# A change to a kernel

A Trainium2 kernel in Tile. Each change is traced through the code before it is run; then its result is given, and at the end why.

## The inputs

From the reference program:

~~~python
kernel_name = 'mk_prb_d1_jaxref_r8_6bbae1'
~~~

The reference program's inputs, by name, type and shape:

~~~text
L0_attn_x: float32 [32, 256, 128]
L0_attn_Wq: float32 [128, 128]
L0_attn_Wk: float32 [128, 128]
L0_attn_Wv: float32 [128, 128]
L0_attn_Wo: float32 [128, 128]
L0_ffn_ln1_w: float32 [128]
L0_ffn_ln1_b: float32 [128]
L0_ffn_in_proj_w: float32 [384, 128]
L0_ffn_in_proj_b: float32 [384]
L0_ffn_out_proj_w: float32 [128, 128]
L0_ffn_out_proj_b: float32 [128]
L0_ffn_ln2_w: float32 [128]
L0_ffn_ln2_b: float32 [128]
L0_ffn_router_w: float32 [8, 128]
L0_ffn_w1: float32 [8, 128, 256]
L0_ffn_w2: float32 [8, 256, 128]
~~~

## The kernel

This version passes the check below.

~~~python
import math
from contextlib import ExitStack
import numpy as np
import concourse.bass as bass
import concourse.tile as tile
from concourse import mybir
from concourse._compat import with_exitstack
from concourse.ap import dram_disjoint_views
F32 = mybir.dt.float32
BF16 = mybir.dt.bfloat16
I32 = mybir.dt.int32
AF = mybir.ActivationFunctionType
ALU = mybir.AluOpType
AX = mybir.AxisListType
PSUM = bass.MemoryType.PSUM
P = 128
NB = 32
SEQ = 256
NH, HD = 16, 8
NE, FF = 8, 256
NCHUNK = 16
NTILE = 64
BLK = 256
NBLK = 2 * NTILE * P // BLK + NE - 1
EPS = 1e-5
NEG = -1.0e30
C_ID = 0
C_HALF = C_ID + P
C_M4 = C_HALF + 2
C_CAUSAL = C_M4 + 4
C_IOTA = C_CAUSAL + 32
C_TRI = C_IOTA + NE
C_ONES = C_TRI + P
C_BLK = C_ONES + P
C_BEFORE = C_BLK + NBLK
C_CEN = C_BEFORE + NE * NE
C_ALL = C_CEN + P
def constants():
    c = np.zeros((P, C_ALL), np.float32)
    c[:, C_ID:C_ID + P] = np.eye(P)
    for n in range(NH):
        g, m = n // 2 % 2, n // 4 * 2 + n % 2
        for d in range(HD):
            o = C_CEN + 64 * g + 8 * m + d
            c[8 * n:8 * n + 8, o] -= 1.0 / HD
            c[8 * n + d, o] += 1.0
    p = np.arange(P)
    c[p, C_HALF + (p // 16) % 2] = 1.0
    c[p, C_M4 + (p // 8) % 4] = 1.0
    c[:, C_CAUSAL:C_CAUSAL + 32] = np.where(np.arange(32)[None, :] <= (p % 32)[:, None], 0.0, NEG)
    c[:, C_IOTA:C_IOTA + NE] = np.arange(NE) - NE
    c[:, C_TRI:C_TRI + P] = p[:, None] < p[None, :]
    c[:, C_ONES:C_ONES + P] = 1.0
    c[:, C_BLK:C_BLK + NBLK] = BLK * np.arange(NBLK)
    e = np.arange(NE)
    c[:, C_BEFORE:C_BEFORE + NE * NE] = (e[None, :] < e[:, None]).reshape(1, -1)
    return c
@with_exitstack
def block_kernel(
    ctx: ExitStack,
    tc: tile.TileContext,
    x: bass.AP,
    Wq: bass.AP,
    Wk: bass.AP,
    Wv: bass.AP,
    Wo: bass.AP,
    ln1_w: bass.AP,
    ln1_b: bass.AP,
    in_proj_w: bass.AP,
    in_proj_b: bass.AP,
    out_proj_w: bass.AP,
    out_proj_b: bass.AP,
    ln2_w: bass.AP,
    ln2_b: bass.AP,
    router_w: bass.AP,
    w1: bass.AP,
    w2: bass.AP,
    consts: bass.AP,
    out: bass.AP,
):
    nc = tc.nc
    ctx.enter_context(nc.allow_non_contiguous_dma(reason="vectors over partitions"))
    xv = x.rearrange("s (i k c) e -> i c s k e", c=4, k=4)
    cp = ctx.enter_context(tc.tile_pool(name="cp", bufs=1))
    cst = cp.tile([P, C_CEN], F32, name="cst")
    ident = cst[:, C_ID:C_ID + P]
    half = cst[:, C_HALF:C_HALF + 2]
    iota = cst[:, C_IOTA:C_IOTA + NE]
    znT = cp.tile([P, NCHUNK, 512], F32, name="znT")
    zx = cp.tile([P, NTILE, P], F32, name="zx")
    lg = cp.tile([P, NTILE, NE], F32, name="lg")
    dp = ctx.enter_context(tc.tile_pool(name="dp", bufs=1, space=bass.MemoryType.DRAM))
    resd = dp.tile([NB, SEQ, P], F32, name="resd")
    xsd = dp.tile([NBLK * BLK, P], F32, name="xsd")
    ysd = dp.tile([NBLK * BLK, P], F32, name="ysd")
    vald = dp.tile([NCHUNK, P, 4, 16 * (HD + 1)], F32, name="vald")
    posd = dp.tile([NB, SEQ, 2], I32, name="posd")
    gated = dp.tile([NB, SEQ, 2], F32, name="gated")
    xsd_views = dram_disjoint_views(xsd, 2 * NTILE)
    rnd = dp.tile([SEQ, NB], F32, name="rnd")
    rv = resd.rearrange("s (i k c) e -> i c s k e", c=4, k=4)
    vec = cp.tile([P, 7], F32, name="vec")
    bz = cp.tile([P, 3, 1], F32, name="bz")
    l1w, l1b, l2w, l2b = (vec[:, n:n + 1] for n in range(4))
    bq, bk, bv = (vec[:, n:n + 1] for n in range(4, 7))
    bout = cp.tile([P, P], F32, name="bout")
    identb = cp.tile([P, P], BF16, name="identb")
    causalb = cp.tile([P, 32], BF16, name="causalb")
    bk4 = cp.tile([P, 4], F32, name="bk4")
    mhalf = cp.tile([P, 4, 1], F32, name="mhalf")
    mvall = cp.tile([P, NTILE, 2], F32, name="mvall")
    rsall = cp.tile([P, NTILE, 1], F32, name="rsall")
    rall = cp.tile([P, NTILE], F32, name="rall")
    rpos = cp.tile([P, 2, 2, NB], F32, name="rpos")
    wqkv = cp.tile([P, 3, P], F32, name="wqkv")
    wo = cp.tile([P, P], F32, name="wo")
    inT = cp.tile([P, 2, P], F32, name="inT")
    inV = cp.tile([P, 5, 32], F32, name="inV")
    outX = cp.tile([P, P + NE], F32, name="outX")
    outT, rP = outX[:, 0:P], inV[:, 4, 0:NE]
    rT = cp.tile([P, NE], F32, name="rT")
    rows = cp.tile([P, 3, NE], F32, name="rows")
    bh = ctx.enter_context(tc.tile_pool(name="bh", bufs=2))
    axs = ExitStack()
    ax = axs.enter_context(tc.tile_pool(name="ax", bufs=7))
    def load(i):
        xt = ax.tile([P, 4, P], F32, tag="xt", name=f"xt{i}")
        for c in range(4):
            nc.sync.dma_start(xt[32 * c:32 * c + 32], xv[i, c])
        return xt
    pu = ctx.enter_context(tc.tile_pool(name="pu", bufs=4, space=PSUM))
    pw = ctx.enter_context(tc.tile_pool(name="pw", bufs=4, space=PSUM))
    def bank_u(shape, name):
        return pu.tile(shape, F32, tag="u", name=name)
    def bank_w(shape, name):
        return pw.tile(shape, F32, tag="w", name=name)
    late = znT[:, NCHUNK - 2:NCHUNK].rearrange("p i t -> p (i t)").rearrange("p (n m) -> p n m", m=P)
    ipw, opw, qkw, rw, bvs = late[:, 0:3], late[:, 3], late[:, 4:6], late[0:NE, 6], late[:, 7]
    qkT, ccen, l1bs = zx[:, NTILE - 2:NTILE], zx[:, NTILE - 3], zx[:, NTILE - 4]
    ipb, bT = zx[:, NTILE - 7:NTILE - 4], zx[:, NTILE - 8]
    def loads():
        xts[0] = load(0)
        for n, v in enumerate((ln1_w, ln1_b, ln2_w, ln2_b)):
            nc.scalar.dma_start(vec[:, n:n + 1], v.rearrange("(p o) -> p o", o=1))
        nc.scalar.dma_start(vec[:, 4:7], in_proj_b.rearrange("(t p) -> p t", p=P))
        nc.sync.dma_start(cst, consts[:, 0:C_CEN])
        nc.sync.dma_start(ipw, in_proj_w.rearrange("(t p) e -> p t e", p=P))
        nc.scalar.dma_start(opw, out_proj_w)
        nc.scalar.dma_start(l1bs, ln1_b.partition_broadcast(P))
        nc.scalar.dma_start(rw, router_w)
        nc.scalar.dma_start(bout, out_proj_b.partition_broadcast(P))
        xts[1] = load(1)
        nc.sync.dma_start(qkw[:, 0, :], Wq)
        nc.sync.dma_start(qkw[:, 1, :], Wk)
        xts[2] = load(2)
        nc.sync.dma_start(ccen, consts[:, C_CEN:C_ALL])
        nc.sync.dma_start(wqkv[:, 2, :], Wv)
        nc.sync.dma_start(wo, Wo)
    def set_in():
        pt = bank_u([P, 4, P], "pt0")
        for n in range(3):
            nc.tensor.transpose(pt[:, n, :], ipw[:, n, :], ident)
        nc.tensor.transpose(pt[:, 3, :], opw, ident)
        pr = bank_u([P, NE], "ptr")
        nc.tensor.transpose(pr, rw, ident[0:NE, 0:NE])
        nc.vector.tensor_scalar(inT, pt[:, 0:2, :], l1w, None, ALU.mult)
        nc.vector.memset(inV[:, 4, :], 0.0)
        nc.vector.tensor_scalar(
            inV[:, 0:4, :].rearrange("p j (g d) -> p j g d", g=4),
            pt[:, 2, :].rearrange("p (g j d) -> p j g d", j=4, g=4),
            l1w, None, ALU.mult,
        )
        nc.vector.tensor_copy(rT, pr)
        nc.vector.tensor_scalar(rP, rT, l2w, None, ALU.mult)
        nc.vector.tensor_tensor(ipb, ipw, l1bs.unsqueeze(1).to_broadcast([P, 3, P]), ALU.mult)
        nc.vector.tensor_reduce(bz, ipb, AX.X, ALU.add)
        nc.vector.tensor_tensor(vec[:, 4:7], vec[:, 4:7], bz.rearrange("p n o -> p (n o)"), ALU.add)
        nc.vector.tensor_scalar(bk4, cst[:, C_M4:C_M4 + 4], bk, None, ALU.mult)
        nc.vector.tensor_copy(outT, pt[:, 3, :])
        nc.vector.tensor_copy(bvs, bv.to_broadcast([P, P]))
        pbo = bank_u([P, P], "pbo")
        nc.tensor.matmul(pbo, bvs, outT, start=True, stop=True)
        nc.vector.tensor_tensor(bout, bout, pbo, ALU.add)
    def set_rest():
        pt = bank_w([P, 3, P], "pt1")
        nc.tensor.transpose(pt[:, 0, :], qkw[:, 0, :], ident)
        nc.tensor.transpose(pt[:, 1, :], qkw[:, 1, :], ident)
        nc.tensor.transpose(pt[:, 2, :], bout, ident)
        nc.vector.tensor_copy(qkT, pt[:, 0:2, :])
        nc.vector.tensor_copy(bT, pt[:, 2, :])
        nc.vector.tensor_copy(bvs, l2b.to_broadcast([P, P]))
        pb = bank_w([P, 2, P], "pqkw")
        for n in range(2):
            nc.tensor.matmul(pb[:, n, :], qkT[:, n, :], ccen, start=True, stop=True)
        nc.vector.tensor_copy(wqkv[:, 0:2, :], pb)
        pr = bank_w([P, 4, NE], "prr")
        nc.tensor.matmul(pr[:, 0, :], bT, rP, start=True, stop=True)
        nc.tensor.matmul(pr[:, 1, :], cst[:, C_ONES:C_ONES + P], rP, start=True, stop=True)
        nc.tensor.matmul(pr[:, 2, :], bvs, rT, start=True, stop=True)
        nc.tensor.matmul(pr[:, 3, :], opw, rP, start=True, stop=True)
        nc.vector.tensor_copy(rows, pr[:, 0:3, :])
        nc.vector.tensor_copy(outX[:, P:P + NE], pr[:, 3, :])
    NV, NQ = 3, 2
    vaugs = [bh.tile([P, 2, NH, 32], F32, tag=f"va{n}", name=f"va{n}", bufs=1) for n in range(NV)]
    mts = [bh.tile([P, 2, P], F32, tag=f"mt{n}", name=f"mt{n}", bufs=1) for n in range(2)]
    qkts = [bh.tile([P, 2, 2, 2, 8, 16], F32, tag=f"qk{n}", name=f"qk{n}", bufs=1) for n in range(NQ)]
    def set_second(n):
        if n < NV:
            va = vaugs[n]
            nc.gpsimd.memset(va, 0.0)
            for h in range(2):
                nc.gpsimd.memset(va.rearrange("p i (m h) d -> p (i m) h d", h=2)[:, :, h, 16 + h:17 + h], 1.0)
        if n < 2:
            nc.gpsimd.memset(mts[n], 0.0)
            nc.gpsimd.memset(qkts[n], 0.0)
            for ti in range(2):
                nc.gpsimd.memset(qkts[n][:, ti, 1].rearrange("p g m r -> p (g m) r")[:, :, 9:10], 1.0)
    apools = ExitStack()
    a1 = apools.enter_context(tc.tile_pool(name="a1", bufs=1))
    a2 = apools.enter_context(tc.tile_pool(name="a2", bufs=2))
    vs = [a1.tile([P, 4, 4, 4, HD + 1], F32, tag=f"v{n}", name=f"v{n}") for n in range(2)]
    vbs = [a1.tile([P, 4, 4, 16 * (HD + 1)], F32, tag=f"vb{n}", name=f"vb{n}") for n in range(2)]
    def set_values(n):
        nc.gpsimd.memset(vs[n].rearrange("p j k g d -> p (j k g) d")[:, :, HD:HD + 1], 1.0)
        nc.gpsimd.memset(vbs[n], 0.0)
    NZ = 32
    zero = a1.tile([P, 1, NBLK * BLK // NZ], F32, tag="zero", name="zero")
    xsz = xsd.rearrange("(p r) w -> p (r w)", p=P).rearrange("p (n w) -> p n w", n=NZ)
    def clear(n):
        nc.sync.dma_start(xsz[:, 3 * n:min(3 * n + 3, NZ)], zero.to_broadcast([P, min(3, NZ - 3 * n), NBLK * BLK // NZ]))
    xts, rss, nrm, r2s, mvs, zns, qTs, kbt, scs, prs, pTs, wps, os, oTs, x1s = ({} for _ in range(15))
    def stats(src, tag, i, bufs=2):
        st = a2.tile([P, 4, 6], F32, tag="st", name=f"st{tag}{i}")
        if tag == "c":
            mv, rs = mvall[:, 4 * i:4 * i + 4, :], rsall[:, 4 * i:4 * i + 4, :]
        else:
            mv = a2.tile([P, 4, 2], F32, tag="mv", name=f"mv{i}")
            rs = a2.tile([P, 4, 1], F32, tag="rs", name=f"rs{i}")
        for k in range(4):
            nc.vector.bn_stats(st[:, k, :], src[:, k, :])
            nc.vector.bn_aggr(mv[:, k, :], st[:, k, :])
        nc.gpsimd.tensor_scalar(rs, mv[:, :, 1:2], EPS, None, ALU.add)
        nc.gpsimd.tensor_tensor(rs, rs, mhalf, ALU.pow)
        return mv, rs
    def measure(i):
        mv, rs = stats(xts[i], "a", i)
        nb = a2.tile([P, 4, 1], F32, tag="nb", name=f"nb{i}")
        nc.gpsimd.tensor_tensor(nb, mv[:, :, 0:1], rs, ALU.mult)
        nc.gpsimd.tensor_scalar(nb, nb, -1.0, None, ALU.mult)
        r2 = a2.tile([P, 4, 1], F32, tag="r2", name=f"r2{i}")
        nc.gpsimd.tensor_tensor(r2, rs, rs, ALU.mult)
        nc.gpsimd.tensor_tensor(r2, r2, mv[:, :, 1:2], ALU.mult)
        nc.gpsimd.tensor_scalar(r2, r2, EPS, None, ALU.add)
        nc.gpsimd.tensor_tensor(r2, r2, mhalf, ALU.pow)
        r2s[i] = r2
        nrm[i] = rs, nb, r2
    def invert(i):
        nc.vector.reciprocal(rall[:, 4 * i:4 * i + 4], r2s.pop(i).rearrange("p k o -> p (k o)"))
    def tokens(i):
        return zx[:, 4 * i:4 * i + 4]
    def norms(i):
        rs, nb, r2 = nrm.pop(i)
        for k in range(4):
            nc.scalar.activation(
                tokens(i)[:, k, :], xts[i][:, k, :], AF.Identity, bias=nb[:, k, :], scale=rs[:, k, :]
            )
        zns[i] = a2.tile([P, 4, P], F32, tag="zn", name=f"zn{i}")
        nc.gpsimd.tensor_tensor(zns[i], tokens(i), r2.to_broadcast([P, 4, P]), ALU.mult)
    def transposed(src, tag, i):
        pt = bank_u([P, 4, P], f"pt{tag}{i}")
        for k in range(4):
            nc.tensor.transpose(pt[:, k, :], src[:, k, :], ident)
        return pt.rearrange("p k t -> p (k t)")
    def turn_in(i):
        nc.scalar.copy(znT[:, i, :], transposed(zns.pop(i), "b", i))
        nc.gpsimd.tensor_tensor(tokens(i), tokens(i), bout.unsqueeze(1).to_broadcast([P, 4, P]), ALU.add)
    def project_in(i):
        zT = znT[:, i, :]
        pk = bank_w([P, 512], f"pk{i}")
        nc.tensor.matmul(pk, inT[:, 1, :], zT, start=True, stop=True)
        kb = kbt[i] = a2.tile([P, 4, 512], F32, tag="kb", name=f"kb{i}")
        for j in range(4):
            m = cst[:, C_M4 + j:C_M4 + j + 1]
            nc.scalar.activation(kb[:, j, :], pk, AF.Identity, bias=bk4[:, j:j + 1], scale=m)
        pq = bank_u([P, 512], f"pq{i}")
        nc.tensor.matmul(pq, inT[:, 0, :], zT, start=True, stop=True)
        qTs[i] = a2.tile([P, 512], F32, tag="qT", name=f"qT{i}")
        nc.scalar.activation(qTs[i], pq, AF.Identity, bias=bq, scale=1.0)
        v = vs[i % 2]
        for h in range(2):
            pv = bank_u([P, 5, 2, 32], f"pv{i}_{h}")
            for k in range(2):
                o = (2 * h + k) * P
                nc.tensor.matmul(pv[:, :, k, :], zT[:, o:o + P], inV, start=True, stop=True)
            nc.scalar.copy(
                v[:, :, 2 * h:2 * h + 2].rearrange("p j k g d -> p j (k g) d")[:, :, :, 0:HD],
                pv[:, 0:4].rearrange("p j k (g d) -> p j (k g) d", d=HD),
            )
            t = slice(4 * i + 2 * h, 4 * i + 2 * h + 2)
            nc.vector.tensor_tensor(
                lg[:, t, :], pv[:, 4, :, 0:NE], rall[:, t].unsqueeze(2).to_broadcast([P, 2, NE]), ALU.mult
            )
        nc.sync.dma_start(vald[i], v.rearrange("p j k g d -> p j (k g d)"))
    def spread(i):
        for j in range(4):
            nc.sync.dma_start(
                vbs[i % 2][32 * j:32 * j + 32, j], vald[i].rearrange("(c t) j w -> j t c w", c=4)[j]
            )
    def scores(i):
        qT, kb = qTs.pop(i), kbt.pop(i)
        sc = scs[i] = [bank_w([P, 4, P], f"sc{i}_{g}") for g in range(4)]
        for g in range(4):
            nc.tensor.matmul(
                sc[g].rearrange("p k (j t) -> p (k j) t", t=32),
                identb,
                causalb.unsqueeze(1).to_broadcast([P, 16, 32]),
                start=True,
                stop=True,
            )
        for k in range(4):
            for g in range(4):
                r = 32 * g
                for c in range(4):
                    o = k * P + 32 * c
                    nc.tensor.matmul(
                        sc[g][32 * c:32 * c + 32, k, :],
                        qT[r:r + 32, o:o + 32],
                        kb[r:r + 32, :, o:o + 32],
                        start=False,
                        stop=True,
                        skip_group_check=True,
                    )
        prs[i] = [
            a2.tile([P, 2, 16, 32], F32, tag=f"pr{h}", name=f"pr{i}_{h}", bufs=1) for h in range(2)
        ]
    def lessened(i, g):
        s = scs[i][g].rearrange("p k (j t) -> p (k j) t", t=32)
        mx = a2.tile([P, 16, 1], F32, tag="mx", name=f"mx{i}_{g}")
        nc.vector.tensor_reduce(mx, s, AX.X, ALU.max)
        nc.vector.tensor_tensor(prs[i][g // 2][:, g % 2], s, mx.to_broadcast([P, 16, 32]), ALU.subtract)
    def exponents(i, h):
        nc.scalar.activation(prs[i][h], prs[i][h], AF.Exp, scale=1.0 / math.sqrt(HD))
    def turn_weights(i, g):
        pT = a2.tile([P, 512], F32, tag="pT", name=f"pT{i}_{g}", bufs=5)
        pr = prs[i][g // 2][:, g % 2].rearrange("p (k j) t -> p k (j t)", k=4)
        nc.scalar.copy(pT, transposed(pr, f"p{g}_", i))
        pTs[i, g] = pT
    def weigh(i, h):
        vb = vbs[i % 2].rearrange("p j c (k g d) -> p k c g j d", k=4, g=4)
        po = wps[i, h] = bank_u([P, 2, 4, 4, HD + 1], f"po{i}_{h}")
        for k in range(2):
            for g in range(4):
                for c in range(4):
                    o = (2 * h + k) * P + 32 * c
                    nc.tensor.matmul(
                        po[32 * c:32 * c + 32, k, g],
                        pTs[i, g][:, o:o + 32],
                        vb[:, 2 * h + k, c, g],
                        start=True,
                        stop=True,
                    )
        if h == 1:
            for g in range(4):
                del pTs[i, g]
    def divide(i, h):
        if h == 0:
            os[i] = a2.tile([P, 4, P], F32, tag="o", name=f"o{i}", bufs=1)
        ov = os[i].rearrange("p (h k) (a d) -> p h (k a) d", h=2, d=HD)
        pf = wps.pop((i, h)).rearrange("p k g j d -> p (k g j) d")
        den = a2.tile([P, 32, 1], F32, tag="den", name=f"aden{i}_{h}")
        nc.vector.reciprocal(den, pf[:, :, HD:HD + 1])
        nc.vector.tensor_tensor(ov[:, h], pf[:, :, 0:HD], den.to_broadcast([P, 32, HD]), ALU.mult)
    def turn_out(i):
        oTs[i] = a2.tile([P, 512], F32, tag="oT", name=f"oT{i}", bufs=1)
        nc.scalar.copy(oTs[i], transposed(os.pop(i), "o", i))
    def project_out(i):
        oT = oTs.pop(i)
        x1 = x1s[i] = a2.tile([P, 4, P], F32, tag="x1", name=f"x1{i}")
        for h in range(2):
            px = bank_w([P, 2, P + NE], f"px{i}_{h}")
            for k in range(2):
                o = (2 * h + k) * P
                nc.tensor.matmul(px[:, k, :], oT[:, o:o + P], outX, start=True, stop=True)
            nc.vector.tensor_tensor(
                x1[:, 2 * h:2 * h + 2, :], px[:, :, 0:P], tokens(i)[:, 2 * h:2 * h + 2, :], ALU.add
            )
            l = lg[:, 4 * i + 2 * h:4 * i + 2 * h + 2, :]
            nc.vector.tensor_tensor(l, l, px[:, :, P:P + NE], ALU.add)
        mvs[i], rss[i] = stats(x1, "c", i)
        xt = xts.pop(i)
        nc.gpsimd.tensor_tensor(xt, xt, x1, ALU.add)
        for c in range(4):
            nc.sync.dma_start(rv[i, c], xt[32 * c:32 * c + 32])
    def normalise(i, eng, ks):
        x1, mv, rs = x1s[i], mvs[i], rss[i]
        for k in ks:
            eng.tensor_scalar(
                tokens(i)[:, k, :], x1[:, k, :], mv[:, k, 0:1], rs[:, k, :], ALU.subtract, ALU.mult
            )
    def scale_back():
        pr = bank_u([NTILE, P], "pra")
        nc.tensor.transpose(pr, rall, ident)
        ra = a1.tile([NTILE, P], F32, tag="ra", name="ra")
        nc.vector.tensor_copy(ra, pr)
        nc.sync.dma_start(rnd.rearrange("(n c) s -> n (c s)", c=4), ra)
        nc.sync.dma_start(rpos[:, 0], rnd.rearrange("(i t) s -> t i s", t=P))
        nc.vector.tensor_scalar(rpos[:, 1], rpos[:, 0], 1.0 / math.sqrt(HD - 1), None, ALU.mult)
    def chunk(i):
        return 0 <= i < NCHUNK
    def first_rounds():
        loads()
        nc.vector.memset(mhalf, -0.5)
        measure(0)
        nc.gpsimd.tensor_copy(identb, ident)
        nc.gpsimd.tensor_copy(causalb, cst[:, C_CAUSAL:C_CAUSAL + 32])
        norms(0)
        set_in()
        invert(0)
        measure(1)
        set_values(0)
        for i in range(-2, NCHUNK):
            if chunk(i + 5):
                xts[i + 5] = load(i + 5)
            if 0 <= i < (NZ + 2) // 3:
                clear(i)
            if chunk(i + 2):
                turn_in(i + 2)
            if chunk(i - 1):
                weigh(i - 1, 1)
            if chunk(i):
                lessened(i, 2)
            if chunk(i - 1):
                divide(i - 1, 1)
            if chunk(i):
                lessened(i, 3)
                turn_weights(i, 0)
                turn_weights(i, 1)
                exponents(i, 1)
            if chunk(i - 1):
                turn_out(i - 1)
            if chunk(i + 1):
                spread(i + 1)
            if chunk(i + 2):
                project_in(i + 2)
            if i == NCHUNK - 1:
                gather(0)
                gather(1)
                project(0, 0)
                project_rest(0, 0)
            if chunk(i - 1):
                project_out(i - 1)
            if chunk(i):
                turn_weights(i, 2)
                turn_weights(i, 3)
            if i == -2:
                set_rest()
                set_values(1)
                nc.gpsimd.memset(zero, 0.0)
            if 3 <= i < 3 + NV:
                set_second(i - 3)
            if chunk(i + 3):
                norms(i + 3)
            if chunk(i + 3):
                invert(i + 3)
            if chunk(i + 4):
                measure(i + 4)
            if i == NCHUNK - 1:
                project(0, 1)
                project_rest(0, 1)
            if chunk(i - 1):
                normalise(i - 1, nc.gpsimd, (0, 1))
            if chunk(i + 1):
                scores(i + 1)
            if chunk(i + 1):
                lessened(i + 1, 0)
                lessened(i + 1, 1)
                exponents(i + 1, 0)
            if chunk(i):
                weigh(i, 0)
            if i == NCHUNK - 1:
                turn_qk(0)
            if chunk(i):
                divide(i, 0)
            if chunk(i - 1):
                normalise(i - 1, nc.vector, (2, 3))
            if i == NCHUNK - 3:
                scale_back()
    def last_rounds():
        n = NCHUNK - 1
        weigh(n, 1)
        divide(n, 1)
        yield turn_out(n)
        yield project_out(n)
        yield normalise(n, nc.vector, range(4))
    xs_all = znT.rearrange("p i (b s) -> p (i b) s", s=NB)
    NU = 2 * NB
    pps = {}
    xs, ot, qas, kas, exs, pos, oas, res = {}, {}, {}, {}, {}, {}, {}, {}
    def gather(s):
        xs[s] = bh.tile([P, SEQ], F32, tag="xs", name=f"xs{s}", bufs=2)
        nc.scalar.copy(xs[s], xs_all[:, :, s])
    def fetch_residual(s):
        res[s] = b2.tile([P, 2, P], F32, tag="res", name=f"res{s}", bufs=NB // 2 + 4)
        nc.sync.dma_start(res[s], resd[s].rearrange("(i t) e -> t i e", t=P))
    def project(s, ti):
        pp = bank_w([P, 3, P], f"pp{s}_{ti}")
        nc.tensor.matmul(
            pp.rearrange("p n m -> p (n m)"), xs[s][:, ti * P:(ti + 1) * P],
            wqkv.rearrange("p n m -> p (n m)"), start=True, stop=True,
        )
        sq = bh.tile([P, 32, HD], F32, tag="sq", name=f"sq{s}_{ti}", bufs=1)
        pqk = pp[:, 0:2].rearrange("p n (a d) -> p (n a) d", d=HD)
        nc.scalar.activation(sq, pqk, AF.Square, scale=rpos[:, 1, ti, s:s + 1])
        qk = qkts[s % NQ][:, ti].rearrange("p n g m r -> p (n g m) r")
        nc.scalar.activation(qk[:, :, 0:HD], pqk, AF.Identity, scale=rpos[:, 0, ti, s:s + 1])
        pps[s, ti] = pp, sq
    def project_rest(s, ti):
        pp, sq = pps.pop((s, ti))
        vo = vaugs[s % NV][:, ti].rearrange("p (m h) d -> p m h d", h=2)
        pi = pp[:, 2].rearrange("p (m h d) -> p m h d", h=2, d=HD)
        r = rpos[:, 0, ti, s:s + 1]
        nc.scalar.activation(vo[:, :, 0, 0:8], pi[:, :, 0], AF.Identity, scale=r)
        qk = qkts[s % NQ][:, ti].rearrange("p n g m r -> p (n g m) r")
        nc.vector.tensor_reduce(qk[:, :, HD:HD + 1], sq, AX.X, ALU.add)
        nc.vector.tensor_scalar(vo[:, :, 1, 8:16], pi[:, :, 1], r, None, ALU.mult)
    def turn_qk(u):
        s, g = divmod(u, 2)
        pp = bank_w([P, 2, 2, P], f"pqk{u}")
        for n in range(2):
            for ti in range(2):
                nc.tensor.transpose(
                    pp[:, n, ti, :], qkts[s % NQ][:, ti, n, g].rearrange("p m r -> p (m r)"), ident
                )
        pp = pp.rearrange("p n t m -> p n (t m)")
        qas[u] = qa = bh.tile([P, SEQ], F32, tag="qa", name=f"qa{u}", bufs=4)
        nc.scalar.copy(qa, pp[:, 0, :])
        kas[u] = ka = bh.tile([P, 2, SEQ], F32, tag="ka", name=f"ka{u}", bufs=4)
        nc.scalar.activation(ka[:, 1, :], pp[:, 1, :], AF.Identity, scale=half[:, 1:2])
        nc.vector.tensor_scalar(ka[:, 0, :], pp[:, 1, :], half[:, 0:1], None, ALU.mult)
    def scores_of(t):
        sm, sT = [], []
        for x in range(2 if t >= 0 else 4 if t % 4 == 2 and t < -2 else 2 if t == -2 else 0):
            if t + LEAD + x < 8 * NU:
                y = t + LEAD + x
                sm.append((y, (bank_w if x < 2 else bank_u)([P, 2, SEQ], f"sm{y}")))
        for x in range(2):
            if 0 <= t + x < 8 * NU:
                y = t + x
                sT.append((y, bank_u([P, 2, SEQ], f"sT{y}")))
        for i in range(2):
            for y, sc in sm:
                u, h, r = y // 8, y // 4 % 2, 32 * (y % 4)
                nc.tensor.matmul(
                    sc[:, i, :], qas[u][r:r + 32, i * P:(i + 1) * P], kas[u][r:r + 32, h, :],
                    start=True, stop=True,
                )
            for y, sc in sT:
                u, h, r = y // 8, y // 4 % 2, 32 * (y % 4)
                nc.tensor.matmul(
                    sc[:, i, :], kas[u][r:r + 32, h, i * P:(i + 1) * P], qas[u][r:r + 32, :],
                    start=True, stop=True,
                )
        for y, sc in sm:
            o = 32 * (y % 4) + 16 * (y // 4 % 2) + 9
            nc.vector.tensor_reduce(mts[y // 8 % 2][:, :, o:o + 1], sc, AX.X, ALU.max, negate=True)
        for y, sc in sT:
            exs[y] = b2.tile([P, 2, SEQ], F32, tag="ex", name=f"ex{y}", bufs=10)
            nc.scalar.activation(exs[y], sc, AF.Exp, scale=1.0 / HD)
    def weigh_head(u, h):
        s, g = divmod(u, 2)
        if h == 0:
            pos[u] = bank_u([P, SEQ], f"pav{u}")
        for ti in range(2):
            for j in range(4):
                nc.tensor.matmul(
                    pos[u][32 * j:32 * j + 32, :],
                    vaugs[s % NV][:, ti, 4 * j + 2 * g + h, :],
                    exs[8 * u + 4 * h + j][:, ti, :],
                    start=(h == 0 and ti == 0),
                    stop=(h == 1 and ti == 1),
                )
        if h == 1:
            oas[u] = b2.tile([P, SEQ], F32, tag="oa", name=f"oa{u}")
            nc.scalar.copy(oas[u], pos.pop(u))
    def divide_lessen(u):
        old, new = 0 <= u < NU, 0 <= u + 2 < NU
        pt = bank_u([P, 4, P], f"pt{u}")
        if old:
            oa = oas.pop(u)
            for si in range(2):
                nc.tensor.transpose(pt[:, si, :], oa[:, si * P:(si + 1) * P], ident)
        if new:
            for si in range(2):
                nc.tensor.transpose(pt[:, 2 + si, :], mts[u % 2][:, si, :], ident)
        if old:
            s, g = divmod(u, 2)
            ptv = pt[:, 0:2].rearrange("p i (j r) -> p (i j) r", r=32)
            den = b2.tile([P, 8, 2], F32, tag="den", name=f"den{u}")
            nc.vector.reciprocal(den, ptv[:, :, 16:18])
            if g == 0:
                ot[s] = b2.tile([P, 2, P], F32, tag="ot", name=f"ot{s}")
            nc.vector.tensor_tensor(
                ot[s].rearrange("p i (j g h d) -> p (i j) g h d", g=2, h=2, d=HD)[:, :, g],
                ptv[:, :, 0:16].rearrange("p a (h d) -> p a h d", d=HD),
                den.unsqueeze(3).to_broadcast([P, 8, 2, HD]),
                ALU.mult,
            )
        if new:
            nc.vector.tensor_tensor(
                qas[u + 2], qas[u + 2], pt[:, 2:4].rearrange("p i s -> p (i s)"), ALU.add
            )
    def turn(s):
        pt = bank_u([P, 2, P], f"po{s}")
        o = ot.pop(s)
        for si in range(2):
            nc.tensor.transpose(pt[:, si, :], o[:, si, :], ident)
        oT = b2.tile([P, SEQ], F32, tag="oT", name=f"boT{s}")
        nc.vector.tensor_copy(oT, pt.rearrange("p i s -> p (i s)"))
        return oT
    def close(s, oT):
        py = bank_u([P, 2, P], f"py{s}")
        for i in range(2):
            nc.tensor.matmul(py[:, i, :], oT[:, i * P:(i + 1) * P], wo, start=True, stop=True)
        nc.vector.tensor_tensor(res[s], res[s], py, ALU.add)
        part(s)
    gt = {}
    def r_tile(name, *shape, dt=F32):
        pool = r1 if name in ("gates", "posi", "posb", "gateb", "ebi") else rt
        gt[name] = pool.tile([P, *shape], dt, tag=name, name=name)
        return gt[name]
    all8 = [P, NTILE, NE]
    io = iota.unsqueeze(1).to_broadcast(all8)
    def over8(ap):
        return ap.to_broadcast(all8)
    def first_max(src, m, oh):
        t = gt["t"]
        yield nc.vector.tensor_reduce(m, src, AX.X, ALU.max)
        yield nc.vector.tensor_tensor(t, src, over8(m), ALU.is_equal)
        yield nc.vector.tensor_tensor(t, t, io, ALU.mult)
        yield nc.vector.tensor_reduce(gt["m"], t, AX.X, ALU.min)
        yield nc.vector.tensor_tensor(oh, io, over8(gt["m"]), ALU.is_equal)
    def route():
        m = r_tile("m", NTILE, 1)
        t = r_tile("t", NTILE, NE)
        gates = r_tile("gates", NTILE, 2)
        oh1, oh2 = r_tile("oh1", NTILE, NE), r_tile("oh2", NTILE, NE)
        yield nc.gpsimd.tensor_tensor(
            t, mvall[:, :, 0:1].to_broadcast(all8), rows[:, 1:2, :].to_broadcast(all8), ALU.mult
        )
        yield nc.gpsimd.tensor_tensor(lg, lg, t, ALU.subtract)
        yield nc.gpsimd.tensor_tensor(lg, lg, rows[:, 0:1, :].to_broadcast(all8), ALU.add)
        yield nc.gpsimd.tensor_tensor(lg, lg, rsall.to_broadcast(all8), ALU.mult)
        yield nc.gpsimd.tensor_tensor(lg, lg, rows[:, 2:3, :].to_broadcast(all8), ALU.add)
        yield nc.vector.tensor_reduce(m, lg, AX.X, ALU.max)
        yield nc.vector.tensor_tensor(lg, lg, over8(m), ALU.subtract)
        yield nc.scalar.activation(lg, lg, AF.Exp)
        yield nc.vector.tensor_reduce(m, lg, AX.X, ALU.add)
        yield nc.vector.reciprocal(m, m)
        yield nc.vector.tensor_tensor(lg, lg, over8(m), ALU.mult)
        yield from first_max(lg, gates[:, :, 0:1], oh1)
        yield nc.vector.scalar_tensor_tensor(lg, oh1, -2.0, lg, ALU.mult, ALU.add)
        yield from first_max(lg, gates[:, :, 1:2], oh2)
        a, b = r_tile("cnt0", NTILE, NE), r_tile("cnt1", NTILE, NE)
        yield nc.vector.tensor_tensor(a, oh1, oh2, ALU.add)
        d = 1
        while d < NTILE:
            yield nc.vector.tensor_tensor(b[:, d:], a[:, d:], a[:, 0:NTILE - d], ALU.add)
            yield nc.gpsimd.tensor_copy(b[:, 0:d], a[:, 0:d])
            a, b = b, a
            d *= 2
        pc = bank_w([P, 2, NE], "pc")
        nc.tensor.matmul(pc[:, 0, :], cst[:, C_TRI:C_TRI + P], a[:, NTILE - 1, :], start=True, stop=True)
        nc.tensor.matmul(pc[:, 1, :], cst[:, C_ONES:C_ONES + P], a[:, NTILE - 1, :], start=True, stop=True)
        n8 = r_tile("n8", 2, NE)
        yield nc.vector.tensor_copy(n8, pc)
        cmp1 = r_tile("cmp1", NE, NBLK)
        blks = cst[:, C_BLK:C_BLK + NBLK]
        yield nc.vector.tensor_tensor(
            cmp1,
            n8[:, 1, :].unsqueeze(2).to_broadcast([P, NE, NBLK]),
            blks.unsqueeze(1).to_broadcast([P, NE, NBLK]),
            ALU.is_gt,
        )
        nb = r_tile("nb", NE, 1)
        yield nc.vector.tensor_reduce(nb, cmp1, AX.X, ALU.add)
        yield nc.vector.tensor_scalar(nb, nb, float(BLK), None, ALU.mult)
        cmp2 = r_tile("cmp2", NE, NE)
        before = cst[:, C_BEFORE:C_BEFORE + NE * NE].rearrange("p (a b) -> p a b", b=NE)
        yield nc.vector.tensor_tensor(
            cmp2, before, nb.rearrange("p e o -> p o e").to_broadcast([P, NE, NE]), ALU.mult
        )
        base = r_tile("base", NE, 1)
        yield nc.vector.tensor_reduce(base, cmp2, AX.X, ALU.add)
        yield nc.vector.tensor_tensor(nb, base, nb, ALU.add)
        yield nc.vector.tensor_tensor(
            cmp1.rearrange("p e n -> p (e n)").rearrange("p (n e) -> p n e", e=NE),
            blks.unsqueeze(2).to_broadcast([P, NBLK, NE]),
            nb.rearrange("p e o -> p o e").to_broadcast([P, NBLK, NE]),
            ALU.is_ge,
        )
        eb = r_tile("eb", NBLK, 1)
        yield nc.vector.tensor_reduce(
            eb, cmp1.rearrange("p e n -> p (e n)").rearrange("p (n e) -> p n e", e=NE), AX.X, ALU.add
        )
        ebi = r_tile("ebi", NBLK, 1, dt=I32)
        yield nc.vector.tensor_scalar(ebi, eb, float(NE - 1), None, ALU.min)
        yield nc.vector.tensor_tensor(
            n8[:, 0, :], n8[:, 0, :], base.rearrange("p e o -> p (e o)"), ALU.add
        )
        yield nc.vector.tensor_scalar(n8[:, 0, :], n8[:, 0, :], -1.0, None, ALU.add)
        yield nc.vector.tensor_tensor(a, a, n8[:, 0:1, :].to_broadcast(all8), ALU.add)
        posi = r_tile("posi", NTILE, 2, dt=I32)
        for n, oh in enumerate((oh1, oh2)):
            yield nc.vector.tensor_tensor(oh, oh, a, ALU.mult)
            yield nc.vector.tensor_reduce(m, oh, AX.X, ALU.add)
            yield nc.vector.tensor_copy(posi[:, :, n:n + 1], m)
        fetch_weights()
        for name, dram, src, dt in (("posb", posd, posi, I32), ("gateb", gated, gates, F32)):
            dv = dram.rearrange("s (n c) u -> c s n u", c=4)
            for c in range(4):
                nc.sync.dma_start(dv[c], src[32 * c:32 * c + 32])
            dst = r_tile(name, NB, 2, 2, dt=dt)
            for ti in range(2):
                nc.sync.dma_start(dst[:, :, ti, :], dram[:, ti * P:(ti + 1) * P, :].rearrange("s t u -> t s u"))
        for n in range(2):
            for k in range(NTILE):
                yield nc.gpsimd.indirect_dma_start(
                    xsd_views[n * NTILE + k],
                    bass.IndirectOffsetOnAxis(ap=posi[:, k, n:n + 1], axis=0),
                    zx[:, k, :],
                    None,
                )
    xb, wb, hb, yb = {}, {}, {}, {}
    def fetch_weights():
        wall = r1.tile([P, NE, 2, FF], F32, tag="wall", name="wall")
        nc.sync.dma_start(wall[:, :, 0, :], w1.rearrange("e p f -> p e f"))
        for e in range(NE):
            nc.sync.dma_start(
                wall[:, e, 1, :].rearrange("p (f h) -> p f h", f=2), w2[e].rearrange("(f p) h -> p f h", p=P)
            )
        gt["wall"] = wall
    def fetch(n):
        xb[n] = c2.tile([P, 2, P], F32, tag="xb", name=f"xb{n}", bufs=AHEAD + 1)
        nc.sync.dma_start(xb[n], xsd[n * BLK:(n + 1) * BLK].rearrange("(p j) w -> p j w", j=2))
    def select(n):
        e = nc.vector.value_load(gt["ebi"][0:1, n, :], min_val=0, max_val=NE - 1)
        w = c2.tile([P, 2, FF], F32, tag="w", name=f"w{n}", bufs=4)
        nc.vector.tensor_copy(w, gt["wall"][:, bass.ds(e, 1)].rearrange("p o t f -> p (o t) f"))
        wb[n] = w[:, 0, :], w[:, 1, :].rearrange("p (f h) -> p f h", f=2)
    def enter(n):
        px = bank_u([P, 2, P], f"px{n}")
        for j in range(2):
            nc.tensor.transpose(px[:, j, :], xb[n][:, j, :], ident)
        del xb[n]
        hb[n] = c2.tile([P, BLK], F32, tag="xT", name=f"xT{n}")
        nc.scalar.activation(
            hb[n], px.rearrange("p j t -> p (j t)"), AF.Identity, bias=l2b, scale=l2w
        )
    def hidden(n):
        ph = bank_w([P, 2, BLK], f"ph{n}")
        xT = hb.pop(n)
        for f in range(2):
            nc.tensor.matmul(ph[:, f, :], wb[n][0][:, f * P:(f + 1) * P], xT, start=True, stop=True)
        yb[n] = c2.tile([P, 2, BLK], F32, tag="ge", name=f"ge{n}")
        nc.scalar.activation(yb[n], ph, AF.Gelu)
    def leave(n):
        pe = bank_u([P, 2, P], f"pe{n}")
        ge, w2b = yb.pop(n), wb.pop(n)[1]
        for j in range(2):
            for f in range(2):
                nc.tensor.matmul(
                    pe[:, j, :], ge[:, f, j * P:(j + 1) * P], w2b[:, f, :], start=(f == 0), stop=(f == 1)
                )
        ye = c2.tile([P, 2, P], F32, tag="ye", name=f"ye{n}", bufs=3)
        nc.vector.tensor_copy(ye, pe)
        nc.gpsimd.dma_start(ysd[n * BLK:(n + 1) * BLK].rearrange("(p j) h -> p j h", j=2), ye)
    AHEAD = 6
    def enter_experts():
        for n in range(AHEAD):
            fetch(n)
        for n in range(2):
            select(n)
    def experts(between):
        for n in range(-2, NBLK):
            if n >= 0 and n + AHEAD < NBLK:
                fetch(n + AHEAD)
            if n + 2 < NBLK:
                if n >= 0:
                    select(n + 2)
                enter(n + 2)
            if n == -1:
                between()
            if 0 <= n + 1 < NBLK:
                hidden(n + 1)
            if n >= 0:
                leave(n)
    yg = {}
    left = {s: 2 for s in range(NB)}
    def part(s):
        left[s] -= 1
        if left[s] == 0:
            nc.sync.dma_start(out[s].rearrange("(i t) e -> t i e", t=P), res.pop(s))
    def combine():
        order = [*range(10), *range(NB - 6, NB), *range(10, NB - 6)]
        for i in range(NB + BEHIND):
            if i < NB:
                s = order[i]
                yg[s] = b2.tile([P, 2, 2, P], F32, tag="yg", name=f"yg{s}", bufs=BEHIND + 1)
                for ti in range(2):
                    for n in range(2):
                        yield nc.gpsimd.indirect_dma_start(
                            yg[s][:, ti, n, :],
                            None,
                            ysd,
                            bass.IndirectOffsetOnAxis(ap=gt["posb"][:, s, ti, n:n + 1], axis=0),
                        )
            if i >= BEHIND:
                z = order[i - BEHIND]
                while z not in res:
                    yield True
                y = yg.pop(z)
                yf = y.rearrange("p i n e -> p (i n) e")
                gf = gt["gateb"][:, z].rearrange("p i n -> p (i n)").unsqueeze(2).to_broadcast([P, 4, P])
                nc.gpsimd.tensor_tensor(yf, yf, gf, ALU.mult)
                for n in range(2):
                    nc.gpsimd.tensor_tensor(res[z], res[z], y[:, :, n, :], ALU.add)
                part(z)
    BEHIND = 2
    RESIDUALS = {18 + i: [18 + i, NB - 6 + 2 * i, NB - 5 + 2 * i] for i in range(3)}
    LEAD = 14
    oTb = {}
    todo = []
    def some(n):
        while n > 0 and todo:
            if next(todo[0], None) is None:
                todo.pop(0)
            else:
                n -= 1
    def first_quarter(u):
        if 0 <= u - 1 < NU:
            weigh_head(u - 1, 1)
    def step(t):
        u, x = divmod(t, 8)
        scores_of(t)
        if x == 0 and u != NU // 2:
            first_quarter(u)
        if x == 2:
            if 1 <= u // 2 + 2 < NB:
                project(u // 2 + 2, u % 2)
            if u % 2 == 1 and 0 <= (u - 3) // 2 < NB:
                oTb[(u - 3) // 2] = turn((u - 3) // 2)
            if u % 2 == 0 and 0 <= (u - 4) // 2 < NB:
                close((u - 4) // 2, oTb.pop((u - 4) // 2))
            if 1 <= u // 2 + 2 < NB:
                project_rest(u // 2 + 2, u % 2)
        if x == 4:
            if 0 <= u - 1 < NU or 0 <= u + 1 < NU:
                divide_lessen(u - 1)
            if 1 <= u + 3 < NU:
                turn_qk(u + 3)
            if u % 2 == 0 and 0 <= u // 2 < NB:
                for s in RESIDUALS.get(u // 2, [u // 2] if u // 2 < NB - 6 else []):
                    fetch_residual(s)
        if x == 6:
            if 0 <= u < NU:
                weigh_head(u, 0)
            if u % 2 == 0 and 2 <= u // 2 + 3 < NB:
                gather(u // 2 + 3)
    with tc.manual_schedule():
        first_rounds()
        rest = last_rounds()
        for t in range(-LEAD, 0, 2):
            next(rest, None)
            step(t)
        assert next(rest, 0) == 0
        apools.close()
        axs.close()
        r1 = ctx.enter_context(tc.tile_pool(name="r1", bufs=1))
        b2 = ctx.enter_context(tc.tile_pool(name="b2", bufs=2))
        rts = ExitStack()
        rt = rts.enter_context(tc.tile_pool(name="rt", bufs=1))
        todo.append(route())
        for t in range(0, 8 * NU + 20, 2):
            u, x = divmod(t, 8)
            if t == 4 * NU - 4:
                some(1000)
                rts.close()
                c2 = ctx.enter_context(tc.tile_pool(name="c2", bufs=2))
                enter_experts()
            if t == 4 * NU:
                experts(lambda: first_quarter(u))
                todo.append(combine())
            if u < NU // 2:
                some((2, 1, 1, 0)[x // 2] if t < 96 else (3, 3, 2, 0)[x // 2])
            else:
                some((1, 1, 1, 2)[x // 2])
            step(t)
        some(1000)
_INS = [
    "L0_attn_x", "L0_attn_Wq", "L0_attn_Wk", "L0_attn_Wv", "L0_attn_Wo", "L0_ffn_ln1_w", "L0_ffn_ln1_b",
    "L0_ffn_in_proj_w", "L0_ffn_in_proj_b", "L0_ffn_out_proj_w", "L0_ffn_out_proj_b", "L0_ffn_ln2_w",
    "L0_ffn_ln2_b", "L0_ffn_router_w", "L0_ffn_w1", "L0_ffn_w2",
]
def kernel(**inputs):
    import concourse.bacc as _bacc
    from concourse.bass_utils import run_bass_kernel_spmd as _run
    nc = _bacc.Bacc("TRN2", target_bir_lowering=False, num_devices=1)
    arrays, args = {}, []
    for name, a in [*((n, inputs[n]) for n in _INS), ("consts", constants())]:
        a = np.ascontiguousarray(a)
        arrays[f"in_{name}_dram"] = a
        args.append(nc.dram_tensor(f"in_{name}_dram", a.shape, mybir.dt.from_np(a.dtype), kind="ExternalInput").ap())
    args.append(nc.dram_tensor("out_0_dram", (NB, SEQ, P), F32, kind="ExternalOutput").ap())
    with tile.TileContext(nc) as tc:
        block_kernel(tc, *args)
    r = _run(nc, [arrays], core_ids=[0])
    return r.results[0]["out_0_dram"]
~~~

## The check

Each version is built for the chip and then run in the instruction-level simulator with its race detector on. The run must end, and the outputs must be finite and agree with the reference within bounds. A version can fail by a data race, a semaphore race, a deadlock, NaN or inf, wrong values, a read of memory that it has not written, or a refusal by the build. The simulator fills memory that was never written with NaN and refuses most reads of bytes that still belong to an earlier tile. Tile gives a tile its slot at its first write; tiles of one tag take their slots in the order in which the code first writes them, while other ready work may be reordered; a deadlock over slots is found when the kernel is built.

## Change 1, to the kernel above

~~~diff
--- before.py
+++ after.py
@@ -414,9 +414,9 @@
         nc.gpsimd.tensor_copy(identb, ident)
         nc.gpsimd.tensor_copy(causalb, cst[:, C_CAUSAL:C_CAUSAL + 32])
         norms(0)
+        measure(1)
         set_in()
         invert(0)
-        measure(1)
         set_values(0)
         for i in range(-2, NCHUNK):
             if chunk(i + 5):
@@ -454,12 +454,13 @@
                 turn_weights(i, 3)
             if i == -2:
                 set_rest()
-                set_values(1)
-                nc.gpsimd.memset(zero, 0.0)
             if 3 <= i < 3 + NV:
                 set_second(i - 3)
             if chunk(i + 3):
                 norms(i + 3)
+            if i == -1:
+                set_values(1)
+                nc.gpsimd.memset(zero, 0.0)
             if chunk(i + 3):
                 invert(i + 3)
             if chunk(i + 4):
~~~

### Trace

1. The hunks, in order.
 - Hunk 1, `first_rounds` prologue: `measure(1)` moves ahead of `set_in()` and `invert(0)`. It touches `xts[1]`, the `a2` tags `st`, `mv`, `rs`, `nb`, `r2` (two slots each), `mhalf`, and the dictionaries `r2s` and `nrm`.
 - Hunk 2a: `set_values(1)` and the memset of `zero` leave the `i == -2` block.
 - Hunk 2b: both come back under `i == -1`, after `norms(i + 3)`. They touch `vs[1]`, `vbs[1]` and `zero`, all in pool `a1`.

2. Hunk 1, inputs. `measure(1)` reads `xts[1]`, filled by `xts[1] = load(1)` inside `loads()`, which precedes it. `mhalf` is written by `nc.vector.memset(mhalf, -0.5)` before `measure(0)`. That load waits on nothing that `set_in` produces, so the Vector queue waits a little longer and no cycle forms.

3. Hunk 1, slots. Does `measure(1)` need a slot that only `invert(0)` frees? `measure(0)` takes the first `r2` slot and `measure(1)` the second. The third `r2` request is `measure(2)`, at the end of trip i=-2, after `invert(0)` and `norms(0)` have traced their reads of `r2` for chunk 0. The tags `rs` and `nb` follow the same count, since `norms(0)` has read them. For `st` the third tile also arrives with `measure(2)`. The entries `r2s[0]` and `r2s[1]` have separate keys, so `invert(0)` still pops its own.

4. Hunk 1, aliases. `set_in` writes `ipb` and `bvs` in the late parts of `zx` and `znT`; `measure(1)` writes only its `a2` tiles. No bytes are shared.

5. Hunk 2, `zero`. Its first reader is `clear(n)`, guarded by `0 <= i`, so `clear(0)` comes at i=0. The memset now sits at i=-1, one trip ahead. The new position closes for `zero`.

6. Hunk 2, `vbs[1]`. `set_values(n)` writes `nc.gpsimd.memset(vbs[n], 0.0)`. The block-diagonal copy arrives from `spread(i + 1)`: at i=-1 it is `spread(0)`, into `vbs[0]`; at i=0 it is `spread(1)`, into `vbs[1]`. The memset at the end of i=-1 precedes that, so the zeros do not erase spread data. `weigh(1, 0)` comes at i=1. This buffer is in order.

7. Hunk 2, `vs[1]`. Who writes column `HD` before the first read? The trips run as follows.
 - i=-2: `chunk(i + 2)` gives `project_in(0)`, with `v = vs[0]`. `set_values(0)` ran in the prologue, so column 8 of every 9-wide group holds 1.0.
 - i=-1: `chunk(i + 2)` gives `project_in(1)`, with `v = vs[1]`. This call stands above the new `if i == -1:` block in the loop body.
 - Inside it, `nc.scalar.copy(... [:, :, :, 0:HD], ...)` for h=0 and h=1 fills columns 0 to 7 only. Then `nc.sync.dma_start(vald[i], v.rearrange("p j k g d -> p j (k g d)"))` reads all 9 columns.

8. Is there another writer of `vs[1]` column 8? The tile is created in `vs = [a1.tile(...)]`, and the only write covering `HD:HD + 1` is the memset inside `set_values`. Before the change it ran at the end of i=-2, ahead of `project_in(1)`. Now it follows the DMA in program order, so Tile's tracking makes it a write after that read: the memset waits for the DMA, never the reverse. On every schedule the DMA picks up 64 elements per partition that nothing has written.

9. Are those bytes perhaps left finite by an earlier tile? Pool `a1` opens while `cp`, `bh` and `ax` are all still open, and no earlier SBUF pool has closed. The bytes are therefore fresh and hold the simulator's NaN fill.

10. Consequence if the copy is let through: `vald[1]` carries NaN in column 8, `spread(1)` puts it into `vbs[1]`, and `weigh(1, h)` sums it into `po` column `HD`. `divide` takes `nc.vector.reciprocal(den, pf[:, :, HD:HD + 1])`, so the whole attention output of chunk 1 turns NaN. From `project_in(3)` on the column is 1.0, so chunk 1 alone is the source.

11. Weighing: hunk 1 closes, and `zero` and `vbs[1]` close. The ones column of `vs[1]` does not; the read of unwritten bytes by the `vald[1]` DMA is certain and comes first, with NaN only as its later trace. The forecast is a read of never-written memory, with NaN as the rival label.

Verdict before the run: it reads memory that it has not written, or goes out of bounds (chance of passing: 3 in 100).

### Result

The version read memory that it had not written, or went out of bounds.

~~~text
RuntimeError: Attempt to read data for sbuf tensor v1_115 (id: 36) accessed memory that's partially uninitialized
~~~

## Trying a fix

Steps 7 and 8 found it: `v1_115` is `vs[1]`, whose column `HD` is unwritten when the `vald[1]` DMA in `project_in(1)` reads it at i=-1. The added guard `if i == -1:` is at fault; -2 puts the memset one trip ahead, still after `norms(i + 3)`.

~~~diff
--- before.py
+++ after.py
@@ -459,5 +459,5 @@
             if chunk(i + 3):
                 norms(i + 3)
-            if i == -1:
+            if i == -2:
                 set_values(1)
                 nc.gpsimd.memset(zero, 0.0)
~~~

At i=-2 the block runs after `norms(1)` and before `project_in(1)`, so all 9 columns of `vs[1]` are written before the DMA. `vbs[1]` is still cleared before `spread(1)` and `zero` before `clear(0)`. The block takes no rotating slot and shares no bytes with `norms(1)`. What remains is the early `measure(1)`, whose second slots are free and whose load is already issued; a second fault there is unlikely. Chance of passing: 96 in 100.

The patched version passed the check.

The pass confirms that the ones must be traced before `project_in(1)`; the patched version was not run on a chip. The patch cures the fault. It gives up the one-trip delay of `vbs[1]` and `zero`, though not their place behind `norms(1)`. Only the ones memset had to come earlier; the other two could have stayed at i=-1, before `spread(1)` and `clear(0)`. Neither hunk was tested alone.

## Why change 1 failed

Tile orders accesses to the same bytes by the order in which the code traces them. A write traced after a read waits for that read and can never supply it. Before the change, the call in the `i == -2` block protected the DMA in `project_in(1)`.

A chip would be harmed too (not run): the column feeds the denominators that `divide` inverts, so chunk 1 would be divided by sums of leftover bytes in place of ones.

The trace in hindsight. The cause was reached as well as the outcome. Steps 7 and 8 decided it, by placing `project_in(1)` above the moved block and excluding another writer. Recounted, `spread(1)` at i=0, `weigh(1, 0)` at i=1 and `measure(2)` as third `r2` request hold. The result settles step 9's question: the bytes counted as unwritten. It also settles the rival in step 11, since the run stopped at the read, so the NaN path of step 10 was not run. The patched version keeps hunk 1, and its pass agrees with steps 2 to 4. It does not test the later place of `zero` and `vbs[1]` from steps 5 and 6, because it moves both back to i=-2; those steps rest on the code. Steps 6 and 8 put the memsets at the end of a trip only loosely: `scores(0)` still follows them at i=-1, and before the change `norms(1)` and `measure(2)` followed them at i=-2. Neither conclusion depends on that. No step rested on left-out lines.

To carry over. When a setup call that initialises several buffers is moved later in a pipelined loop, find the first reader of each buffer separately, by trip number and by place in the body. A column that only the setup writes needs its write traced before the first read that covers the column.
